# A change to a kernel

A Trainium2 kernel in raw Bass. Each change is traced through the code before it is run; then its result is given, and at the end why.

## The inputs

The reference program's inputs, by name, type and shape:

~~~text
x: float32 [8, 512, 1024]
ctx_512: float32 [8, 512, 256]
L0_ffn_select_weight: float32 [8, 1024, 8]
L0_ffn_select_mean_diff: float32 [8, 1024]
L0_ffn_imp_center: float32 [8]
L0_ffn_imp_slope: float32 [8]
L0_ffn_lora_update: float32 [8, 1024, 8]
L0_ffn_lora_degen: float32 [8, 1024, 8]
L0_ffn_bias_w: float32 [8, 1024]
L0_ffn_debias_w: float32 [8, 1024]
~~~

## The kernel

This version passes the check below. Parts that the changes do not touch are left out, as marked.

~~~python
import concourse.bass as bass
from concourse import mybir
from contextlib import ExitStack
def xattn_ffn(nc: bass.Bass, x, ctx_in, sel_w, sel_mu, imp_center, imp_slope, lora_up, lora_dn,
              bias_w, debias_w, out):
    f32, f16 = mybir.dt.float32, mybir.dt.float16
    ALU = mybir.AluOpType
    ACT = mybir.ActivationFunctionType
    AX = mybir.AxisListType
    P = 128
    B, S, E = x.shape
    CE = ctx_in.shape[2]
    D = 32
    KV = CE // D
    G = E // D // KV
    ST = S // P
    CB = CE // P
    NX, _, NS = sel_w.shape
    EC = E // P
    UNITS = B * KV
    TILES = B * ST
    EPS = 1e-5
    UP = 16.0
    EXP_SCALE = 1.0 / (UP * UP * D ** 0.5)
    SHIFT_UNIT = 4096.0
    NP3 = 3 * D
    STACK = NP3 + 1
    NE = NX * NS
    WC = 2 * NE + NX
    ONE_ROW = 96
    assert NE + NX <= ONE_ROW and G * D == P and S == 512 and NE + NX <= P
    q_scr = nc.dram_tensor("q_split", [B, 2, KV, P, S], f16, kind="Internal").ap()
    k_scr = nc.dram_tensor("k_split", [B, 2, CB, P, S], f16, kind="Internal").ap()
    o_scr = nc.dram_tensor("x_attended", [B, S, G, KV, D], f32, kind="Internal").ap()
    def wait(eng, sem, count):
        if not isinstance(count, int) or count > 0:
            eng.wait_ge(sem, count)
    with ExitStack() as keep:
        sem = lambda name: keep.enter_context(nc.semaphore(name))
        ident = keep.enter_context(nc.sbuf_tensor("ident", [P, P], f32))
        ones = keep.enter_context(nc.sbuf_tensor("ones", [P, P], f32))
        power = keep.enter_context(nc.sbuf_tensor("power", [P, 1], f32))
        consts_set, ident_set = sem("consts_set"), sem("ident_set")
        SLOTS = 4
        q_stack = keep.enter_context(nc.sbuf_tensor("q_stack", [STACK, SLOTS, G, S], f16))
        k_stack = keep.enter_context(nc.sbuf_tensor("k_stack", [STACK, SLOTS, S], f16))
        high_mem = keep.enter_context(nc.sbuf_tensor("high_mem", [P, SLOTS * S], f32))
# ... lines 48 to 51 left out
        rows_set = sem("rows_set")
        def load_unit(sp, u, part="all"):
            b, h, slot = u // KV, u % KV, u % SLOTS
            c, rows = h * D // P, slice(h * D % P, h * D % P + D)
            high = k_scr[b, 0, c, rows]
            if u > 0 and part != "stack":
                sp.dma_start(q_high[:, slot], q_scr[b, 0, h]).then_inc(m_in[slot], 16)
                sp.dma_start(k_high[:, slot], high.unsqueeze(0).to_broadcast([G, D, S])).then_inc(m_in[slot], 16)
            if part == "highs":
                return
            by_group = lambda part: q_scr[b, part, h].rearrange("(g d) s -> d g s", d=D)
            for row, part in enumerate((0, 0, 1)):
                sp.dma_start(q_stack[row * D:(row + 1) * D, slot], by_group(part)).then_inc(s_in[slot], 16)
            for row, part in enumerate((0, 1, 0)):
                sp.dma_start(k_stack[row * D:(row + 1) * D, slot], k_scr[b, part, c, rows]).then_inc(s_in[slot], 16)
        GROUPS, EARLY = 4, 2
        xa_early = [keep.enter_context(nc.sbuf_tensor(f"xa{i}", [P, ST, E], f32)) for i in range(EARLY)]
        t_in = [sem(f"t_in{i}") for i in range(GROUPS * ST)]
        a_tiles = o_scr.rearrange("b (t p) g h d -> (b t) p (g h d)", p=P)
        kb = lambda name, shape: keep.enter_context(nc.sbuf_tensor(name, shape, f32))
# ... lines 72 to 87 left out
        with ExitStack() as own:
            sb = lambda name, shape, dt: own.enter_context(nc.sbuf_tensor(name, shape, dt))
            BANKS, SUMS = 3, 3
# ... lines 91 to 98 left out
            HALF = KV // 2
# ... lines 100 to 103 left out
            Q_PART, K_PART, PRODUCTS = KV * 2 * P, CB * 2 * P, 3 * NX * NS * EC
# ... lines 105 to 111 left out
            UPFRONT = 2 + ST
# ... lines 113 to 121 left out
            psum = own.enter_context(nc.psum_tensor("psum", [P, 8, S], f32))
# ... lines 123 to 130 left out
            stats3 = sb("stats3", [P, 2, 2, 6], f32)
            mv3 = sb("mv3", [P, GROUPS, ST, 2], f32)
            var_eps3 = sb("var_eps3", [P, ST], f32)
            rstd3 = sb("rstd3", [P, GROUPS, ST], f32)
            neg_mr = sb("neg_mr", [P, GROUPS, ST], f32)
            z_sb = sb("z_sb", [P, ST, WC], f32)
            sq = sel_sb[:].rearrange("p n c s -> p (n c s)")[:, 0:ST * NE].rearrange("p (t m) -> p t m", t=ST)
            rows = upd_sb[:].rearrange("p n c s -> p (n c s)")[:, 0:12 * ST * NX].rearrange(
                "p (j t n) -> p j t n", j=12, t=ST)
            y_sq = sb("y_sq", [P, 2, ST], f32)
            top = sb("top", [P, 2, ST], f32)
            z_e = sb("z_e", [P, ST, NX], f32)
            x_scale = sb("x_scale", [P, GROUPS, ST], f32)
            skip_part = sb("skip_part", [P, ST], f32)
            shift_in = [sem("shift_in0"), sem("shift_in1")]
            v_sem = [sem("v_in0"), sem("v_in1")]
            a_out = [sem("a_out0"), sem("a_out1")]
            xo_in, o_scaled = [sem("xo_in0"), sem("xo_in1")], sem("o_scaled")
            max_scored, reduced, max_turned = sem("max_scored"), sem("reduced"), sem("max_turned")
            shift_made, scored, exped, pv_done = sem("shift_made"), sem("scored"), sem("exped"), sem("pv_done")
            front_done, back_done, den_done = sem("front_done"), sem("back_done"), sem("den_done")
            last_sums = sem("last_sums")
            x_in = [sem("x_in0"), sem("x_in1")]
            x_first = [sem(f"x_first{i}") for i in range(UPFRONT)]
            first_in, early_out = sem("first_in"), sem("early_out")
            half_scored, half_reduced = sem("half_scored"), sem("half_reduced")
            stats_done, mv_done, var_ready = sem("stats_done"), sem("mv_done"), sem("var_ready")
            rstd_done, xn_done = sem("rstd_done"), sem("xn_done")
            turned, high_done, low_done = sem("turned"), sem("high_done"), sem("low_done")
            split_out = sem("split_out")
            o_taken, den_taken, inv_made, o_made = sem("o_taken"), sem("den_taken"), sem("inv_made"), sem("o_made")
            t_out = [sem(f"t_out{i}") for i in range(ST)]
            ln_chain, gate_chain = sem("ln_chain"), sem("gate_chain")
            var_ready3, rstd_done3, y_done = sem("var_ready3"), sem("rstd_done3"), sem("y_done")
            y_turned, yT_done, z_done = sem("y_turned"), sem("yT_done"), sem("z_done")
            z_read, e_ready, e_done, mix_done = sem("z_read"), sem("e_ready"), sem("e_done"), sem("mix_done")
            mix_turned, mixT_done, r_done, final = sem("mix_turned"), sem("mixT_done"), sem("r_done"), sem("final")
            block = own.enter_context(nc.Block())
            NSC = ST * G
            AHEAD, HALVED = 2, 2
            LEAD = ST + ST // 2
            live = lambda u: 0 <= u < UNITS
            stored = lambda pairs: 32 * (pairs - 1) if pairs > 1 else 32 * pairs
            maxima_at = lambda u, t: ((u * ST + t + LEAD) // ST, (t + LEAD) % ST)
            FIRST, PIECES = ST + 1, 3
            tile_of = lambda u: (u + AHEAD) // 2 + FIRST
            whole = lambda n: FIRST <= n < TILES
            BEGIN = ((0, 4, 9, 13, NSC), (0, 4, 8, 12, NSC))
            MIDST = ((2, 6, 11, 15), (2, 6, 10, 14))
            NORM_AT = 13
            DOWN_AT, FOLD_AT = ((-AHEAD, ST - 1), (1 - AHEAD, 0)), (1 - AHEAD, ST - 1)
            filled = [("part", n, i) for n in range(FIRST) for i in range(PIECES)]
            for u in range(-AHEAD, UNITS + 2):
                for t in range(ST):
                    scores = [("score", u, n) for n in range(BEGIN[u % 2][t], BEGIN[u % 2][t + 1])] if live(u) else []
                    half = MIDST[u % 2][t] - BEGIN[u % 2][t]
                    if u % 2 == 1 and t < PIECES and whole(tile_of(u)):
                        filled.append(("part", tile_of(u), t))
                    filled += scores[:half]
                    if t == 2 and live(u + 1):
                        filled.append(("max", u + 1, 0))
                    filled += scores[half:]
                    if t == (ST - 1 if u % 2 == 1 else 2) and live(u - 1):
                        filled.append(("den", u - 1, 0))
            KEPT = {"score": 2, "max": 2, "den": (5, 5), "part": 6}
            bank_of, bank_before, free_at, last_in = {}, {}, [0] * BANKS, [None] * BANKS
            for i, use in enumerate(filled):
                bank = min(range(BANKS), key=lambda b: free_at[b])
                if use[0] == "part" and use[1] >= FIRST and use[2] > 0:
                    bank = bank_of["part", use[1], use[2] - 1]
                bank_of[use] = bank
                if last_in[bank] is not None:
                    bank_before[use] = last_in[bank]
                kept = KEPT["den"][use[1] % 2] if use[0] == "den" else KEPT[use[0]]
                free_at[bank], last_in[bank] = max(i, free_at[bank]) + kept + 1, use
            spare = [i for i in range(BANKS) if i != bank_of["den", UNITS - 1, 0]]
            y_ps = s_ps.rearrange("p (t c) s -> p t (c s)", t=2).rearrange("p t (c m) -> p t c m", m=P)
            z_ps = st_ps[:, spare[0]].rearrange("p (t w) -> p t w", t=2)
            mix_ps = st_ps[:, 1 - spare[0]].rearrange("p (t m) -> p t m", t=ST)
            pair = lambda first: psum[:, first:first + 2].rearrange("p a s -> p (a s)")
            r_ps = pair(G + BANKS - 1)
            LAST_R = 6
            SPREAD = {ST * B - LAST_R + i: (r_ps, pair(0), pair(2))[i % 3] for i in range(LAST_R)}
            result_bank = lambda n: SPREAD.get(n, r_ps)
            previous = lambda n: n - 3 if n - 3 in SPREAD else n - 1
            def x_landed(eng, n):
                if n < UPFRONT:
                    eng.wait_ge(x_first[n], 32)
                else:
                    eng.wait_ge(x_in[n % 2], 32 * ((n - UPFRONT) // 2 + 1))
            def steps(eng, body):
                for q in range(B + 1):
                    body(q, q % GROUPS, q < B, q > 0)
            o_tiles = out.rearrange("b (t p) e -> (b t) p e", p=P)
            @block.gpsimd
            def _(pool):
                pool.memset(ident[:], 0.0).then_inc(ident_set, 1)
                pool.memset(ones[:], 1.0).then_inc(consts_set, 1)
                pool.memset(power[:], -0.5).then_inc(consts_set, 1)
                pool.wait_ge(ident_set, 1)
                pool.affine_select(out=ident[:], in_=ident[:], compare_op=ALU.not_equal, fill=1.0,
                                   base=0, pattern=[[-1, P]], channel_multiplier=1
                                   ).then_inc(consts_set, 1)
                def inverse_root(n):
                    k = n % 2
                    wait(pool, var_ready, n + 1)
                    wait(pool, xn_done, n - 1)
                    pool.tensor_tensor(rstd[:, k:k + 1], var_eps[:, k:k + 1], power[:], ALU.pow
                                       ).then_inc(rstd_done, 1)
                    pool.wait_ge(rstd_done, 2 * n + 1)
                    pool.tensor_scalar(neg_mean[:, k:k + 1], mv[:, k, 0:1], rstd[:, k:k + 1], -1.0,
                                       ALU.mult, ALU.mult).then_inc(rstd_done, 1)
                pool.wait_ge(consts_set, 3)
                pool.memset(k_stack[NP3:STACK], SHIFT_UNIT).then_inc(rows_set, 1)
                pool.wait_ge(rows_set, 1)
                for n in range(3):
                    inverse_root(n)
                by_rows = lambda w: w.rearrange("n (p c) s -> p n (c s)", c=EC)
                pool.dma_start(sel_sb[:].rearrange("p n c s -> p n (c s)"), by_rows(sel_w)).then_inc(w_in, 16)
                pool.dma_start(upd_sb[:].rearrange("p n c s -> p n (c s)"), by_rows(lora_up)).then_inc(w_in, 16)
                pool.dma_start(deg_sb[:].rearrange("p n c s -> p n (c s)"), by_rows(lora_dn)).then_inc(w_in, 16)
                inverse_root(3)
                pool.dma_start(mu_sb[:], sel_mu.rearrange("n (p c) -> p n c", c=EC)).then_inc(w_in, 16)
                pool.dma_start(deb_sb[:], debias_w.rearrange("n (p c) -> p n c", c=EC)).then_inc(w_in, 16)
# ... lines 255 to 262 left out
                for n in range(ST, FIRST):
                    inverse_root(n)
                pool.wait_ge(w_in, 80)
                for n, w in enumerate((sel_sb, upd_sb)):
# ... lines 267 to 270 left out
                pool.tensor_scalar(w_all[:, :, 2 * NE:], mu_sb[:].rearrange("p n c -> p c n"), -2.0, None,
                                   ALU.mult).then_inc(prep, 1)
                inverse_root(FIRST)
                for n, (w, m) in enumerate(((sel_sb, mu_sb), (upd_sb, deb_sb))):
                    pool.tensor_tensor(prod[:, n], w[:].rearrange("p n c s -> p n s c"),
                                       m[:].unsqueeze(2).to_broadcast([P, NX, NS, EC]), ALU.mult)
                pool.tensor_scalar(prod[:, 2, :, 1, :], mu_sb[:], -1.0, None, ALU.mult).then_inc(prep, 1)
                pool.wait_ge(prep, 2)
                pool.tensor_tensor(prod[:, 2, :, 0, :], prod[:, 2, :, 1, :], mu_sb[:], ALU.mult).then_inc(prep, 1)
                pool.wait_ge(prep, 3)
                both, mean = prod[:, 0:2].rearrange("p k n s c -> p (k n s) c"), prod[:, 2, :, 0, :]
                for i, width in enumerate((4, 2, 1)):
                    for terms, total in ((both, c_part[:, 0:2 * NE]), (mean, c_part[:, 2 * NE:WC])):
                        sum_to = total.unsqueeze(2) if width == 1 else terms[:, :, 0:width]
                        last = pool.tensor_tensor(sum_to, terms[:, :, 0:width], terms[:, :, width:2 * width], ALU.add)
                    last.then_inc(prep, 1)
                    pool.wait_ge(prep, 4 + i)
                def normalise(u):
                    half, h = u // HALF % 2, u % HALF
                    wait(pool, inv_made, u + 1)
                    wait(pool, o_taken, u + 1)
                    turned_rows = o_t[:, u % 2].rearrange("p (a d) -> p a d", d=D)
                    pool.tensor_tensor(turned_rows, turned_rows,
                                       inv[:, u % 2].unsqueeze(2).to_broadcast([P, S // D, D]),
                                       ALU.mult).then_inc(o_scaled, 1)
                    wait(pool, xo_in[half], 16 * G * HALF * (u // KV + 1))
                    wait(pool, o_scaled, u + 1)
                    pool.tensor_tensor(o_all[:, half, :, h, :], o_all[:, half, :, h, :], turned_rows,
                                       ALU.add).then_inc(o_made, 1)
                def row_root(q, k, t):
                    n = ST * q + t
                    wait(pool, ln_chain, 2 * n + 2)
                    pool.tensor_scalar(var_eps3[:, t:t + 1], mv3[:, k, t, 1:2], EPS, None, ALU.add
                                       ).then_inc(var_ready3, 1)
                    wait(pool, var_ready3, n + 1)
                    pool.tensor_tensor(rstd3[:, k, t:t + 1], var_eps3[:, t:t + 1], power[:],
                                       ALU.pow).then_inc(rstd_done3, 1)
                    wait(pool, rstd_done3, 2 * n + 1)
                    pool.tensor_scalar(neg_mr[:, k, t:t + 1], mv3[:, k, t, 0:1], rstd3[:, k, t:t + 1], -1.0,
                                       ALU.mult, ALU.mult).then_inc(rstd_done3, 1)
                for u in range(-AHEAD, UNITS + 2):
                    if u == UNITS + 1:
                        row_root(1, 1, 0)
                        row_root(1, 1, 1)
                    if 0 <= u - 1 < UNITS - 1:
                        wait(pool, exped, NSC * u)
                        wait(pool, den_done, u - 1)
                        pool.tensor_tensor(sums[:, (2 * u - 1) % SUMS], probs[:, (u - 1) % 2, 2],
                                           probs[:, (u - 1) % 2, 3], ALU.add).then_inc(back_done, 1)
                    if u == UNITS - 1:
                        for t in range(ST):
                            row_root(0, 0, t)
                    if live(u - 2):
                        normalise(u - 2)
                    if u % 2 == 1 and whole(tile_of(u) + 1):
                        inverse_root(tile_of(u) + 1)
                    if 0 <= u < UNITS - 1:
                        wait(pool, exped, NSC * u + NSC // 2)
                        wait(pool, den_done, u - 1)
                        pool.tensor_tensor(sums[:, 2 * u % SUMS], probs[:, u % 2, 0], probs[:, u % 2, 1],
                                           ALU.add).then_inc(front_done, 1)
                for n in range(ST + 2, TILES):
                    row_root(n // ST, n // ST % GROUPS, n % ST)
            @block.sync
            def _(sp):
                def load_x(n):
                    b, t = n // ST, n % ST
                    last_use = n - UPFRONT if n < UPFRONT + 2 else n - 2
                    landed = x_first[n] if n < UPFRONT else x_in[n % 2]
                    if n >= UPFRONT:
                        sp.wait_ge(turned, PIECES * last_use + 1)
                    sp.dma_start(x_tile(n), x[b, t * P:(t + 1) * P, :]).then_inc(landed, 16)
                    sp.dma_start(c_tile(n), ctx_in[b, t * P:(t + 1) * P, :]).then_inc(landed, 16)
                def load_first_highs(pair):
                    last = 2 * pair + 1
                    cols = slice(2 * pair * P, 2 * (pair + 1) * P)
                    sp.wait_ge(high_done, PIECES * last + 2)
                    if pair == 0:
                        sp.dma_start(q_high[:, 0, cols], q_main[:, 0, 0, :]).then_inc(first_in, 16)
                    for g in range(pair, G):
                        sp.dma_start(k_high[g * D:(g + 1) * D, 0, cols], k_parts_of(last)[0:D, 0, 0, :]
                                     ).then_inc(first_in, 16)
                def store_split(n):
                    b, cols = n // ST, slice((n - 1) % ST * P, (n % ST + 1) * P)
                    landed = early_out if n // 2 == 1 else split_out
                    wait(sp, low_done, PIECES * (n + 1))
                    sp.dma_start(q_scr[b, :, :, :, cols].rearrange("l h p s -> p (l h) s"),
                                 q_parts_of(n)[:].rearrange("p l h s -> p (l h) s")).then_inc(landed, 16)
                    sp.dma_start(k_scr[b, :, :, :, cols].rearrange("l h p s -> p (l h) s"),
                                 k_parts_of(n)[:].rearrange("p l h s -> p (l h) s")).then_inc(landed, 16)
                def send_shift(u):
                    wait(sp, shift_made, u + 1)
                    sp.dma_start(q_stack[NP3:STACK, u % SLOTS].rearrange("r g s -> r (g s)"),
                                 shift[:, u % 2, :]).then_inc(shift_in[u % 2], 16)
                def load_v(u):
                    wait(sp, pv_done, ST * (u - 1))
                    sp.dma_start(v_in[:, u % 2], ctx_in[u // KV, :, u % KV * D:(u % KV + 1) * D]
                                 .rearrange("(t p) d -> p t d", p=P)).then_inc(v_sem[u % 2], 16)
                def store_half(u):
                    b, half = u // KV, u // HALF % 2
                    wait(sp, o_made, u + 1)
                    for g in range(G):
                        sp.dma_start(o_scr[b, :, g, half * HALF:(half + 1) * HALF, :]
                                     .rearrange("(a c) h d -> c a (h d)", c=D),
                                     o_all[g * D:(g + 1) * D, half].rearrange("c a h d -> c a (h d)")
                                     ).then_inc(a_out[half], 16)
                def load_addend(j, g):
                    b, half = j // 2, j % 2
                    wait(sp, a_out[half], 64 * b)
                    for h in range(HALF):
                        cols = slice(((half * HALF + h) * G + g) * D, ((half * HALF + h) * G + g + 1) * D)
                        sp.dma_start(o_all[g * D:(g + 1) * D, half, :, h, :],
                                     x[b, :, cols].rearrange("(a c) d -> c a d", c=D)).then_inc(xo_in[half], 16)
# ... lines 384 to 404 left out
                for u in range(-AHEAD, UNITS + 2):
                    n = tile_of(u)
                    if u % 2 == 0 and (n - 1) % 2 == 1 and FIRST <= n - 1 < TILES:
                        store_split(n - 1)
                    if SLOTS <= u + 3 < UNITS:
# ... lines 410 to 412 left out
                        load_unit(sp, u + 3)
                    if live(u) and live(u + 1):
                        load_v(u + 1)
                        send_shift(u + 1)
                    if live(u - 3) and (u - 3) % HALF == HALF - 1:
                        store_half(u - 3)
                    if live(u + 1):
                        for g in ((1,), (2, 3), (), (0,))[u % HALF]:
                            load_addend((u + 1) // HALF, g)
                    if live(u) and u % 2 == 0 and n + 2 < TILES:
                        load_x(n + 2)
                    if u == UNITS - KV:
# ... lines 425 to 432 left out
                def load(q, k, t):
                    n = ST * q + t
                    wait(sp, final, n - GROUPS * ST + 1)
                    for half in range(2):
                        sp.wait_ge(a_out[half], 64 * (q + 1))
                    sp.dma_start(xa[k][:, t, :], a_tiles[n]).then_inc(t_in[ST * k + t], 16)
                def store(q, t):
                    n = ST * q + t
                    sp.wait_ge(final, n + 1)
                    sp.dma_start(o_tiles[n],
                                 x_out[:, t, :]).then_inc(t_out[t], 16)
                def body(q, k, more, before):
                    for t in range(ST):
                        if before:
                            store(q - 1, t)
                        if EARLY < q + GROUPS - 1 < B:
                            load(q + GROUPS - 1, (k + GROUPS - 1) % GROUPS, t)
# ... lines 450 to 463 left out
            def _(pe):
# ... lines 465 to 483 left out
                def score_rows(u, t):
                    if t == 0:
                        pe.wait_ge(m_in[u % SLOTS], 16 * 2 * (u // SLOTS + (u % SLOTS > 0)))
                    wait(pe, reduced, ST * u + t)
                    for g in range(G):
                        rows = slice(g * D, (g + 1) * D)
                        last = pe.matmul(s_ps[:, g, :], q_high[rows, u % SLOTS, t * P:(t + 1) * P],
                                         k_high[rows, u % SLOTS, :], start=True, stop=True)
                    last.then_inc(max_scored, 1)
                def bank_free(*use):
                    what, u, n = bank_before.get(use, ("nothing", 0, 0))
                    if what == "score":
                        pe.wait_ge(exped, NSC * u + n + 1)
                    if what == "max":
                        pe.wait_ge(shift_made, u + 1)
                    if what == "den":
                        pe.wait_ge(den_taken, u + 1)
                    if what == "part":
                        pe.wait_ge(low_done, PIECES * u + n + 1)
                def turn_part(n, i):
                    if i == 0:
                        x_landed(pe, n)
                    else:
                        wait(pe, xn_done, n + 1)
                    bank_free("part", n, i)
                    bank = st_ps[:, bank_of["part", n, i], :]
                    for c in range(CB if i == 0 else KV // 2):
                        src = c_tile(n) if i == 0 else x_tile(n)[:, (i - 1) * E // 2:i * E // 2]
                        last = pe.transpose(bank[:, c * P:(c + 1) * P], src[:, c * P:(c + 1) * P], ident[:])
                    last.then_inc(turned, 1)
                def score_keys(u, begin, end):
                    if begin == 0:
                        wait(pe, s_in[u % SLOTS], 96 * (u // SLOTS + 1))
                        wait(pe, shift_in[u % 2], 16 * (u // 2 + 1))
                    for n in range(begin, end):
                        t, g = n // G, n % G
                        bank_free("score", u, n)
                        for row in range(0, P, D):
                            last = pe.matmul(st_ps[row:row + D, bank_of["score", u, n], :],
                                             k_stack[:, u % SLOTS, t * P + row:t * P + row + D],
                                             q_stack[:, u % SLOTS, g, :], start=True, stop=True)
                        last.then_inc(scored, 1)
                def gather(u, t):
                    if u == 0 and t == 0:
                        pe.wait_ge(cst_done, 1)
                    if t == 0:
                        wait(pe, v_sem[u % 2], 16 * (u // 2 + 1))
                        wait(pe, o_taken, u)
                    wait(pe, exped, NSC * u + G * (t + 1))
                    for g in range(G):
                        last = pe.matmul(o_ps[g * D:(g + 1) * D, :], v_in[:, u % 2, t, :],
                                         probs[:, u % 2, t, g, :], start=(t == 0), stop=(t == ST - 1))
                    last.then_inc(pv_done, 1)
                def first_denominators(u):
                    if u == UNITS - 1:
                        pe.wait_ge(last_sums, 1)
                    else:
                        pe.wait_ge(front_done, u + 1)
                    bank_free("den", u, 0)
                    wait(pe, den_taken, u)
                    for g in range(G):
                        pe.matmul(st_ps[g * D:(g + 1) * D, bank_of["den", u, 0], :], ones[:, 0:D],
                                  sums[:, 2 * u % SUMS, g, :], start=True, stop=False)
                def last_denominators(u):
                    if u == UNITS - 1:
                        pe.wait_ge(last_sums, 2)
                    else:
                        pe.wait_ge(back_done, u + 1)
                    for g in range(G):
                        last = pe.matmul(st_ps[g * D:(g + 1) * D, bank_of["den", u, 0], :], ones[:, 0:D],
                                         sums[:, (2 * u + 1) % SUMS, g, :], start=False, stop=True)
                    last.then_inc(den_done, 1)
                def turn_max(u):
                    wait(pe, reduced, ST * (u + 1))
                    bank_free("max", u, 0)
                    pe.transpose(st_ps[0:G * ST, bank_of["max", u, 0], 0:P], row_max[:, u % 2, :], ident[:]).then_inc(max_turned, 1)
                def turn_down(half):
                    pe.wait_ge(prep, 1)
                    wait(pe, down_copied, half)
                    for i in range(4):
                        last = pe.transpose(o_ps[0:NE, i * P:(i + 1) * P], deg_cols[:, 4 * half + i, :], ident[:])
                    last.then_inc(down_turned, 1)
                def fold_constants():
                    pe.wait_ge(prep, 6)
                    pe.wait_ge(b_in, 48)
                    pe.wait_ge(down_copied, 2)
                    pe.matmul(o_ps[:, 0:WC + 2 * NX], ones[:], c_part[:], start=True, stop=True
                              ).then_inc(folded, 1)
# ... lines 572 to 576 left out
                for u in range(-AHEAD, UNITS + 2):
                    for t in range(ST):
                        if u == -1 and t == 2:
                            turn_max(0)
                        if 0 <= maxima_at(u, t)[0] < HALVED:
                            first_rows(*maxima_at(u, t))
                        elif live(maxima_at(u, t)[0]):
                            score_rows(*maxima_at(u, t))
                        if t == ST - 1 and live(u - 1) and live(u) and u % 2 == 0:
                            last_denominators(u - 1)
                        if t == 0 and live(u - 2) and u % 2 == 0 and u < UNITS:
                            last_denominators(u - 2)
                        if u % 2 == 1 and t < PIECES and whole(tile_of(u)):
                            turn_part(tile_of(u), t)
                        if (u, t) in DOWN_AT:
                            turn_down(DOWN_AT.index((u, t)))
                        if (u, t) == FOLD_AT:
                            fold_constants()
                        if live(u):
                            score_keys(u, BEGIN[u % 2][t], MIDST[u % 2][t])
                        if u == UNITS - 1:
                            score_keys(u, MIDST[u % 2][t], BEGIN[u % 2][t + 1])
                        if t == 0:
                            if live(u - 1):
                                gather(u - 1, ST - 1)
                        elif live(u):
                            gather(u, t - 1)
                        if t == 2 and 0 < u + 1 < UNITS:
                            turn_max(u + 1)
                        if 0 <= u < UNITS - 1:
                            score_keys(u, MIDST[u % 2][t], BEGIN[u % 2][t + 1])
                        if t == (ST - 1 if u % 2 == 1 else 2) and live(u - 1) and live(u):
                            first_denominators(u - 1)
                        if u == UNITS - 1 and t == ST - 1:
                            last_denominators(u - 1)
                def turn(q, t):
                    n = ST * q + t
                    if n == 0:
                        pe.wait_ge(reduced, ST * UNITS)
                    wait(pe, y_done, n + 1)
                    wait(pe, yT_done, n - 1)
                    for c in range(EC):
                        last = pe.transpose(y_ps[:, t % 2, c, :], y[:, t % 2, c:E:EC], ident[:])
                    last.then_inc(y_turned, 1)
                def project(q, t):
                    n = ST * q + t
                    if n == 0:
                        pe.wait_ge(exped, NSC * UNITS)
                        pe.wait_ge(den_taken, UNITS - 1)
                    wait(pe, yT_done, n + 1)
                    if t % 2 == 0:
                        wait(pe, z_read, ST // 2 * q + t // 2)
                    for c in range(EC):
                        last = pe.matmul(z_ps[:, t % 2, 0:WC], yT[:, t % 2, c, :], w_all[:, c, :],
                                         start=(c == 0), stop=(c == EC - 1))
                    last.then_inc(z_done, 1)
                def turn_mix(q):
                    if q == 0:
                        pe.wait_ge(den_taken, UNITS)
                        pe.wait_ge(o_taken, UNITS)
                    wait(pe, mix_done, q + 1)
                    wait(pe, mixT_done, q)
                    for t in range(ST):
                        last = pe.transpose(mix_ps[:, t, :], mix[:, t, :], ident[:])
                    last.then_inc(mix_turned, 1)
                def result(q, t):
                    n = ST * q + t
                    wait(pe, mixT_done, q + 1)
                    if n - 1 in SPREAD and n - 3 not in SPREAD:
                        wait(pe, yT_done, ST * B + n - (ST * B - LAST_R) - 2)
                    else:
                        wait(pe, final, previous(n) + 1)
                    for half in range(2):
                        last = pe.matmul(result_bank(n)[:, half * 512:(half + 1) * 512], mixT[:, t, :],
                                         down[:, half * 512:(half + 1) * 512], start=True, stop=True)
                    last.then_inc(r_done, 1)
# ... lines 653 to 688 left out
            def _(act):
                def copy_down(half):
                    act.wait_ge(down_turned, half + 1)
                    act.activation(down[0:NE, :].rearrange("m (p c) -> m c p", c=EC)[:, 4 * half:4 * half + 4, :],
                                   o_ps[0:NE].rearrange("m (c p) -> m c p", p=P), ACT.Copy
                                   ).then_inc(down_copied, 1)
                def copy_constants():
                    act.wait_ge(folded, 1)
                    act.activation(cst[:], o_ps[:, 0:WC + 2 * NX], ACT.Copy).then_inc(cst_done, 1)
                    act.wait_ge(cst_done, 1)
                    act.activation(neg_slope[:], cst[:, WC + NX:], ACT.Copy, scale=-1.0).then_inc(cst_done, 1)
                def make_shift(u):
                    wait(act, max_turned, u + 1)
                    wait(act, shift_in[u % 2], 16 * (u // 2))
                    act.activation(shift[:, u % 2, :], st_ps[0:G * ST, bank_of["max", u, 0], 0:P], ACT.Copy,
                                   scale=-1.0 / SHIFT_UNIT).then_inc(shift_made, 1)
                def normalise_tile(n):
                    act.wait_ge(rstd_done, 2 * n + 2)
                    act.activation(x_tile(n), x_tile(n), ACT.Identity, scale=rstd[:, n % 2:n % 2 + 1],
                                   bias=neg_mean[:, n % 2:n % 2 + 1]).then_inc(xn_done, 1)
                def high_part(n, i):
                    cols = slice(n % 2 * P, (n % 2 + 1) * P)
                    wait(act, turned, PIECES * n + i + 1)
                    if n % 2 == 0 and i == 0 and n >= ST:
                        act.wait_ge(split_out, stored(n // 2))
                    bank = st_ps[:, bank_of["part", n, i], :]
                    if i == 0:
                        act.activation(k_parts_of(n)[:, 0, :, cols],
# ... lines 717 to 724 left out
                for n in range(FIRST):
# ... lines 726 to 729 left out
                    for i in range(1, PIECES):
                        high_part(n, i)
                def normalise(q, k, t):
                    n = ST * q + t
                    if n == 0:
                        act.wait_ge(split_out, stored(2 * B))
                    wait(act, rstd_done3, 2 * n + 2)
                    wait(act, y_turned, n - 1)
                    act.activation(y[:, t % 2, :].rearrange("p (h g d) -> p h g d", h=KV, g=G),
                                   xa[k][:, t, :].rearrange("p (g h d) -> p h g d", h=KV, g=G),
                                   ACT.Identity, scale=rstd3[:, k, t:t + 1], bias=neg_mr[:, k, t:t + 1]).then_inc(y_done, 1)
                for u in range(-AHEAD, UNITS):
                    tile = tile_of(u)
                    for t in range(ST):
                        if u % 2 == 1 and t < PIECES and whole(tile):
                            high_part(tile, t)
                        if (u, t) in DOWN_AT:
# ... lines 747 to 749 left out
                        if t == ST - 1 and u == -AHEAD:
                            normalise_tile(tile)
                        if live(u):
                            s = u % 2
                            for n in range(BEGIN[u % 2][t], BEGIN[u % 2][t + 1]):
                                keys, g = n // G, n % G
                                if g == 0:
                                    wait(act, pv_done, ST * (u - 2) + keys + 1)
                                    wait(act, front_done if keys < ST // 2 else back_done, u - 1)
                                if n == MIDST[u % 2][2] and live(u + 1):
                                    make_shift(u + 1)
                                if n == NORM_AT and u % 2 == 0 and whole(tile):
                                    normalise_tile(tile)
                                wait(act, scored, NSC * u + n + 1)
                                act.activation(probs[:, s, keys, g, :], st_ps[:, bank_of["score", u, n], :], ACT.Exp,
                                               scale=EXP_SCALE).then_inc(exped, 1)
                        elif t == 2 and live(u + 1):
                            make_shift(u + 1)
                def copy_yT(q, t):
                    n = ST * q + t
                    if n == 0:
                        act.wait_ge(max_scored, ST * UNITS)
                    wait(act, y_turned, n + 1)
                    wait(act, z_done, n - 1)
                    act.activation(yT[:, t % 2], y_ps[:, t % 2], ACT.Copy).then_inc(yT_done, 1)
                def body(q, k, more, before):
                    following = more and not (isinstance(q, int) and q == B - 1)
                    after = (k + 1) % GROUPS
                    if not before:
                        normalise(q, k, 0)
                        normalise(q, k, 1)
                        copy_yT(q, 0)
                        normalise(q, k, 2)
                        copy_yT(q, 1)
                        normalise(q, k, 3)
                        copy_yT(q, 2)
                    if before:
# ... lines 787 to 791 left out
                    if following:
                        normalise(q + 1, after, 0)
                    if more:
                        copy_yT(q, 3)
                    if following:
                        normalise(q + 1, after, 1)
                        copy_yT(q + 1, 0)
                        normalise(q + 1, after, 2)
                    if more:
                        wait(act, e_ready, q + 1)
                        act.activation(z_e[:], rows[:, 7], ACT.Exp).then_inc(e_done, 1)
                    if following:
                        copy_yT(q + 1, 1)
                        normalise(q + 1, after, 3)
                        copy_yT(q + 1, 2)
                steps(act, body)
            @block.vector
            def _(dve):
                def first_largest(u, t):
                    for half in range(2):
                        wait(dve, max_scored if half else half_scored, ST * u + t + 1)
                        dve.reduce_max(row_max[:, u, 2 * half * ST + t:2 * (half + 1) * ST:ST],
                                       s_ps[:, 2 * half:2 * half + 2], AX.X
                                       ).then_inc(reduced if half else half_reduced, 1)
                def largest(u, t):
                    if t == 0:
                        wait(dve, max_turned, u - 1)
                    wait(dve, max_scored, ST * u + t + 1)
                    dve.reduce_max(row_max[:, u % 2, t:G * ST:ST], s_ps[:], AX.X).then_inc(reduced, 1)
                def take_rows(u):
                    wait(dve, pv_done, ST * (u + 1))
                    wait(dve, o_made, u - 1)
                    dve.transpose(o_t[:, u % 2, :], o_ps[:]).then_inc(o_taken, 1)
                def take_denominators(u):
                    wait(dve, den_done, u + 1)
                    wait(dve, inv_made, u)
                    dve.transpose(den_t[:], st_ps[:, bank_of["den", u, 0], :]).then_inc(den_taken, 1)
                def invert(u):
                    wait(dve, den_taken, u + 1)
                    wait(dve, o_made, u - 1)
                    dve.reciprocal(inv[:, u % 2, :], den_t[:, 0:S:D]).then_inc(inv_made, 1)
                def moments(n):
                    first_moments(n)
                    last_moments(n)
                def first_moments(n):
                    x_landed(dve, n)
                    dve.bn_stats(stats[:, n % 2, 0, :], x_tile(n)[:, 0:512])
                def last_moments(n):
                    dve.bn_stats(stats[:, n % 2, 1, :], x_tile(n)[:, 512:1024]).then_inc(stats_done, 1)
                def variance(n):
                    dve.wait_ge(stats_done, n + 1)
                    wait(dve, rstd_done, 2 * (n - 1))
                    dve.bn_aggr(mv[:, n % 2], stats[:, n % 2]).then_inc(mv_done, 1)
                def guard(n):
                    k = n % 2
                    dve.wait_ge(mv_done, n + 1)
                    dve.tensor_scalar_add(var_eps[:, k:k + 1], mv[:, k, 1:2], EPS).then_inc(var_ready, 1)
                def low_part(n, i):
                    cols = slice(n % 2 * P, (n % 2 + 1) * P)
                    dve.wait_ge(high_done, PIECES * n + i + 1)
                    bank = st_ps[:, bank_of["part", n, i], :]
                    if i == 0:
                        dve.scalar_tensor_tensor(out=k_parts_of(n)[:, 1, :, cols],
                                                 in0=bank[:, 0:CE].rearrange("p (c s) -> p c s", s=P), scalar=UP,
                                                 in1=k_parts_of(n)[:, 0, :, cols], op0=ALU.mult, op1=ALU.subtract
                                                 ).then_inc(low_done, 1)
                    else:
                        heads = slice(4 * i - 4, 4 * i)
                        dve.scalar_tensor_tensor(out=q_parts_of(n)[:, 1, heads, cols],
                                                 in0=bank.rearrange("p (c s) -> p c s", s=P), scalar=UP,
                                                 in1=q_parts_of(n)[:, 0, heads, cols], op0=ALU.mult, op1=ALU.subtract
                                                 ).then_inc(low_done, 1)
                def statistics(n):
                    moments(n)
                    variance(n)
                    guard(n)
                for n in range(2):
                    statistics(n)
                for n in range(FIRST):
                    low_part(n, 0)
                    if n + 2 <= FIRST:
                        statistics(n + 2)
                    for i in range(1, PIECES):
                        low_part(n, i)
                LN = 2
                ARGS, GATE = 7, 15
                def row_moments(q, k, t):
                    n, s = ST * q + t, t % 2
                    wait(dve, t_in[ST * k + t], 16 * (q // GROUPS + 1))
                    dve.bn_stats(stats3[:, s, 0, :], xa[k][:, t, 0:512])
                    dve.bn_stats(stats3[:, s, 1, :], xa[k][:, t, 512:1024]).then_inc(ln_chain, 1)
                    dve.wait_ge(ln_chain, LN * n + 1)
                    dve.bn_aggr(mv3[:, k, t, :], stats3[:, s]).then_inc(ln_chain, 1)
                def sum_last(half):
                    u, first = UNITS - 1, 2 * half
                    dve.wait_ge(exped, NSC * u + NSC // 2 * (half + 1))
                    dve.wait_ge(den_done, u - 1 + half)
                    dve.tensor_tensor(sums[:, (2 * u + half) % SUMS], probs[:, u % 2, first], probs[:, u % 2, first + 1],
                                      ALU.add).then_inc(last_sums, 1)
                for u in range(-AHEAD, UNITS + 1):
                    n = tile_of(u)
                    early, late = live(u) and u % 2 == 0 and whole(n + 1), u % 2 == 1 and whole(n)
                    for t in range(ST):
                        if u == 1 - AHEAD and t == 2:
                            statistics(FIRST + 1)
                        if 0 <= maxima_at(u, t)[0] < HALVED:
                            first_largest(*maxima_at(u, t))
                        elif live(maxima_at(u, t)[0]):
                            largest(*maxima_at(u, t))
                        if late and t < PIECES:
                            low_part(n, t)
                        if t == 0 and live(u - 2) and u % 2 == 0:
                            take_denominators(u - 2)
                        if u == UNITS and t == 0:
                            sum_last(1)
                        if t == 0 and live(u - 1):
                            take_rows(u - 1)
                        if t == 1 and live(u - 2):
                            invert(u - 2)
                        if early and t == 0 and u == 0:
                            first_moments(n + 1)
                        if early and t == 1:
                            last_moments(n + 1)
                        if early and t == 2:
                            variance(n + 1)
                            guard(n + 1)
                        if live(u) and u % 2 == 1 and t == ST - 1 and whole(tile_of(u + 1) + 1):
                            first_moments(tile_of(u + 1) + 1)
                        if t == ST - 1 and live(u - 1) and live(u) and u % 2 == 0:
                            take_denominators(u - 1)
                        if u * ST + t in range(ST * UNITS - 6, ST * UNITS - 2):
                            row_moments(0, 0, u * ST + t - (ST * UNITS - 6))
                        if u == UNITS - 1 and t == 2:
                            sum_last(0)
                def read_z(q, pair):
                    n = ST * q + 2 * pair
                    wait(dve, mix_done, q)
                    wait(dve, z_done, n + 2)
                    dve.tensor_tensor(z_sb[:, 2 * pair:2 * pair + 2, :], z_ps[:, :, 0:WC],
                                      cst[:, 0:WC].unsqueeze(1).to_broadcast([P, 2, WC]), ALU.subtract
                                      ).then_inc(z_read, 1)
                row = lambda j: rows[:, j]
                over = lambda v: v.unsqueeze(1).to_broadcast([P, ST, NX])
                each = lambda v: v.unsqueeze(2).to_broadcast([P, ST, NX])
                def linker(q, done):
                    count = [done]
                    def link(ins):
                        count[0] += 1
                        ins.then_inc(gate_chain, 1)
                        dve.wait_ge(gate_chain, GATE * q + count[0])
                    return link, count
                def scores(q, k):
                    link, count = linker(q, 0)
                    dve.wait_ge(z_read, ST // 2 * (q + 1))
                    dve.tensor_tensor(sq[:], z_sb[:, :, 0:NE], z_sb[:, :, 0:NE], ALU.mult)
                    dve.wait_ge(rstd_done3, 2 * ST * (q + 1))
                    link(dve.tensor_tensor(y_sq[:, 0, :], mv3[:, k, :, 1], rstd3[:, k, :], ALU.mult))
                    link(dve.scalar_tensor_tensor(out=y_sq[:, 1, :], in0=y_sq[:, 0, :], scalar=float(E),
                                                  in1=rstd3[:, k, :], op0=ALU.mult, op1=ALU.mult))
                    link(dve.tensor_tensor(row(1), z_sb[:, :, 2 * NE:], each(y_sq[:, 1, :]), ALU.add))
                    dve.reduce_sum(row(2).rearrange("p t n -> p (t n)"),
                                   sq[:].rearrange("p t (n s) -> p (t n) s", n=NX), AX.X)
                    link(dve.reciprocal(row(3), row(1)))
                    link(dve.tensor_tensor(row(4), row(2), row(3), ALU.mult))
                    link(dve.tensor_tensor(row(5), row(4), over(cst[:, WC:WC + NX]), ALU.subtract))
                    link(dve.tensor_tensor(row(6), row(5), over(neg_slope[:]), ALU.mult))
                    dve.tensor_scalar_min(row(7), row(6), 87.0).then_inc(e_ready, 1)
                    assert count[0] == ARGS, count
                def gates(q, k):
                    link, count = linker(q, ARGS)
                    dve.wait_ge(e_done, q + 1)
                    link(dve.tensor_scalar_add(row(8), z_e[:], 1.0))
                    link(dve.reciprocal(row(9), row(8)))
# ... lines 965 to 995 left out
                def body(q, k, more, before):
# ... lines 997 to 1002 left out
                    if not before:
                        take_denominators(UNITS - 1)
                    if following:
                        row_moments(q + 1, after, 1)
# ... lines 1007 to 1028 left out
_INS = ['x', 'ctx_512', 'L0_ffn_select_weight', 'L0_ffn_select_mean_diff', 'L0_ffn_imp_center',
        'L0_ffn_imp_slope', 'L0_ffn_lora_update', 'L0_ffn_lora_degen', 'L0_ffn_bias_w',
        'L0_ffn_debias_w']
def kernel(**inputs):
# ... lines 1033 to 1038 left out
    for name in _INS:
        a = _np.ascontiguousarray(inputs[name])
        arrays[f"in_{name}_dram"] = a
        args.append(nc.dram_tensor(f"in_{name}_dram", a.shape, _mybir.dt.from_np(a.dtype), kind="ExternalInput").ap())
    args.append(nc.dram_tensor("out_0_dram", inputs['x'].shape, _mybir.dt.float32, kind="ExternalOutput").ap())
# ... lines 1044 to 1047 left out
~~~

## The check

Each version is built for the chip and then run in the instruction-level simulator with its race detector on. The run must end, and the outputs must be finite and agree with the reference within bounds. A version can fail by a data race, a semaphore race, a deadlock, NaN or inf, wrong values, a read of memory that it has not written, or a refusal by the build. The simulator fills memory that was never written with NaN and refuses most reads of bytes that still belong to an earlier tile.

## Change 1, to the kernel above

~~~diff
--- before.py
+++ after.py
@@ -177,7 +177,7 @@
             whole = lambda n: FIRST <= n < TILES
             BEGIN = ((0, 4, 9, 13, NSC), (0, 4, 8, 12, NSC))
             MIDST = ((2, 6, 11, 15), (2, 6, 10, 14))
-            NORM_AT = 13
+            NORM_AT, DEN_AT = 13, 1
             DOWN_AT, FOLD_AT = ((-AHEAD, ST - 1), (1 - AHEAD, 0)), (1 - AHEAD, ST - 1)
             filled = [("part", n, i) for n in range(FIRST) for i in range(PIECES)]
             for u in range(-AHEAD, UNITS + 2):
@@ -192,7 +192,7 @@
                     filled += scores[half:]
                     if t == (ST - 1 if u % 2 == 1 else 2) and live(u - 1):
                         filled.append(("den", u - 1, 0))
-            KEPT = {"score": 2, "max": 2, "den": (5, 5), "part": 6}
+            KEPT = {"score": 2, "max": 2, "den": (9, 5), "part": 6}
             bank_of, bank_before, free_at, last_in = {}, {}, [0] * BANKS, [None] * BANKS
             for i, use in enumerate(filled):
                 bank = min(range(BANKS), key=lambda b: free_at[b])
@@ -320,15 +320,15 @@
                     if u == UNITS - 1:
                         for t in range(ST):
                             row_root(0, 0, t)
-                    if live(u - 2):
-                        normalise(u - 2)
-                    if u % 2 == 1 and whole(tile_of(u) + 1):
-                        inverse_root(tile_of(u) + 1)
                     if 0 <= u < UNITS - 1:
                         wait(pool, exped, NSC * u + NSC // 2)
                         wait(pool, den_done, u - 1)
                         pool.tensor_tensor(sums[:, 2 * u % SUMS], probs[:, u % 2, 0], probs[:, u % 2, 1],
                                            ALU.add).then_inc(front_done, 1)
+                    if live(u - 2):
+                        normalise(u - 2)
+                    if u % 2 == 1 and whole(tile_of(u) + 1):
+                        inverse_root(tile_of(u) + 1)
                 for n in range(ST + 2, TILES):
                     row_root(n // ST, n // ST % GROUPS, n % ST)
             @block.sync
@@ -900,19 +900,19 @@
                             largest(*maxima_at(u, t))
                         if late and t < PIECES:
                             low_part(n, t)
-                        if t == 0 and live(u - 2) and u % 2 == 0:
-                            take_denominators(u - 2)
                         if u == UNITS and t == 0:
                             sum_last(1)
                         if t == 0 and live(u - 1):
                             take_rows(u - 1)
-                        if t == 1 and live(u - 2):
+                        if t == DEN_AT and live(u - 2) and u % 2 == 0:
+                            take_denominators(u - 2)
+                        if t == (DEN_AT + 1 if u % 2 == 0 else ST - 1) and live(u - 2):
                             invert(u - 2)
                         if early and t == 0 and u == 0:
                             first_moments(n + 1)
-                        if early and t == 1:
+                        if early and t == 2:
                             last_moments(n + 1)
-                        if early and t == 2:
+                        if late and live(u) and t == 1 and whole(n + 1):
                             variance(n + 1)
                             guard(n + 1)
                         if live(u) and u % 2 == 1 and t == ST - 1 and whole(tile_of(u + 1) + 1):
~~~

### Trace

1. The hunks, in order.
   - `DEN_AT = 1` is a new constant.
   - `KEPT["den"]` goes from (5, 5) to (9, 5). This alters `bank_of`/`bank_before` for the three `st_ps` banks.
   - Pool: the front sum (`sums`, `probs`, `front_done`) moves ahead of `normalise(u - 2)` and `inverse_root`.
   - DVE: `take_denominators(u - 2)` moves from t=0 to t=1, behind `take_rows`. `invert` moves to t=2 (even u) or t=3 (odd u). `last_moments` moves to t=2. `variance`/`guard` move to odd u, t=1.

2. Sizes: EC=8 gives E=1024; `G * D == P` gives G=4, so KV=8 and CE=256. NSC=16, UNITS=8B, FIRST=5.

3. Is `variance` called for the right tile? At even u=0, `first_moments(n + 1)` takes tile 1+5+1=7. At u=1, `tile_of(1)+1` is also 7. For u=2 and 3 it is 8 in both. u=-1 is excluded by `live(u)`, and tile 6 has `statistics(FIRST + 1)`. UNITS is even, so every live even u has a live odd partner and no tile is dropped.

4. Slots of `stats`, `mv`, `var_eps`: `first_moments(8)` at u=1, t=3 uses slot 0, while `variance(7)` at u=1, t=1 uses slot 1. `variance(n)` waits for `rstd_done` 2(n-1), so `inverse_root(n-2)` has finished with `mv` and `var_eps`. `guard(n)` waits for `mv_done`, which puts `bn_aggr` before the next write of that slot.

5. Does `normalise_tile` still get its root? At u=2, n=13, ACT takes tile 7. Pool makes `inverse_root(7)` in iteration 1, from the DVE guard at (1,1). In that iteration Pool first waits for exped 24 and for inv_made 0 (no wait, since u-2=-1 is not live). In u=3 it waits for `invert(1)` at DVE (3,3). That needs PE and ACT only to (3,3), well before ACT's n=13 of u=4. No cycle.

6. Pool reorder: front(u) waits for exped 16u+8 and den_done u-1. ACT's n<8 needs `front_done` u-1 and old `pv_done`, never `normalise(u-2)`. `take_rows(u-1)` at DVE (u,0) needs o_made u-2, which is `normalise(u-3)` in Pool iteration u-1, already ahead of front(u). `take_rows(u)` needs `normalise(u-2)`, but only at DVE (u+1,0). The slot `2u % 3` last held back(u-2), and den_done u-1 covers its PE read. Closed.

7. Can `take_rows` ahead of `take_denominators` lock? At even u, `take_rows(u-1)` waits for PE's gather at (u,0), and DVE's `largest` at (u,1) waits until PE has passed scores 0 to 3. If one of those scores sits in den(u-2)'s bank, PE waits for `den_taken` u-1, and DVE never gets there. The allocation decides.

8. Running `filled`: 15 first parts leave `free_at` at 35, 36, 37 (i=14), far above i, so only differences matter: 0, 1, 2. Unit -1: parts 7, 14, 21 on bank 0, max to bank 1: (21,4,2). After u=0: (27,25,26). In u=1 the parts take bank 1 to 46; scores and max fill banks 2 and 0; s12 to s15 reach (51,49,50). den(0) takes bank 1: 49+10=59. Then u=2: s0 bank 2, s1 bank 0, s2 bank 2, s3 bank 0, s4 bank 2, s5 bank 0, giving (60,59,59); s6 ties to bank 1.

9. So the first reuse is n=6, issued at PE (2,1) after its `score_rows`, when DVE can reach its take. Middle and last units: the other banks lie about 0 to 3 above the minimum at den, since 13 threes outweigh the part bank's 21, and later units without parts are evener. With +10 each other bank takes at least three threes, so scores 0 to 5 stay off it. Closed.

10. Single `den_t`: take(even) at (u,1), invert at (u,2), take(odd) at (u,3), invert at (u+1,3), next take at (u+2,1). `inv_made` and `den_taken` waits match that order. `first_denominators(u-1)` at PE (u,2) needs den_taken u-1, given at (u,1). `invert(u-2)` waits o_made u-3, from Pool iteration u-2.

11. End: at DVE (UNITS,0), `sum_last(1)` needs den_done UNITS-1, issued at PE (UNITS-1,3), and `take_rows` needs the gather at PE (UNITS,0), with no den wait printed before it. take and invert of UNITS-2 follow at t=1 and 2. The tail of PE and DVE is left out in part and unguessed.

12. PSUM overlap: the Trainium skill's page on PSUM says two engines in one bank and quadrant collide. Every reuse listed in `filled` still goes through `bank_free`, whose map is rebuilt from the same order PE issues, and PE ends a den before the next score.

13. No fault was found. The riskiest access is a score in den's bank in unit u, t=0, closed by `"den": (9, 5)`. The forecast is a pass.

Verdict before the run: it passes the check (chance of passing: 89 in 100).

### Result

The version passed the check. It also gave the right result on a Trainium2 chip.

## Why change 1 passed

A near version deadlocked:

~~~text
DeadlockException: Deadlock detected!
simulate(): machine quiescent with 25 timeline(s) still parked — deadlock:
  core 0 I-1290: parked on SemWait { wait: SyncWait { sync_type: semaphore, id: 174, ant_name: Some("low_done"), wait_mode: sem_ge_imm, wait_value: Some(18), wait_reg: None }, receive_overhead_ns: 0 }
  core 0 I-130: parked on SemWait { wait: SyncWait { sync_type: semaphore, id: 169, ant_name: Some("var_ready"), wait_mode: sem_ge_imm, wait_value: Some(7), wait_reg: None }, receive_overhead_ns: 8 }
[cut]
~~~

From that version to this one:

~~~diff
--- before.py
+++ after.py
@@ -913,5 +913,5 @@
                         if early and t == 2:
                             last_moments(n + 1)
-                        if late and t == 1 and whole(n + 1):
+                        if late and live(u) and t == 1 and whole(n + 1):
                             variance(n + 1)
                             guard(n + 1)
~~~

The riskiest place is u = -1, because `late` is already true there. `u % 2 == 1` holds for -1, `tile_of(-1)` is 5, and `whole(n + 1)` holds for tile 6 in the run version. Up to that point `statistics` has run for tiles 0 to 5, so `stats_done` can reach 6. Tile 6 gets its moments only from `statistics(FIRST + 1)` at t = 2 of that unit.

Without `live(u)`, `variance(6)` at t = 1 waits for `stats_done` 7. The Vector queue then holds its own producer behind that wait. The printed message fits this. `var_ready` 7 is the wait of `inverse_root(6)`, which `guard(6)` never serves. `low_done` 18 needs `low_part(5, 2)` at t = 2, while `low_part(5, 1)` has brought it to 17. The Vector engine's own parked wait is likely in the cut lines. `live(u)` removes this call.

From u = 1 on, `variance(7)` follows the `last_moments(7)` of u = 0. The Trainium skill's page on PSUM calls the VectorE queue strict FIFO: an in-order queue cannot pass a wait whose increment it issues later.

The moved take is safe too: in unit 2 the den bank is first reused by score 6, after the point where `largest` at (2, 1) can be served.

The trace in hindsight. The forecast was right. Step 3 decided it: it paired `first_moments` with `variance` tile by tile and saw that `live(u)` excludes u = -1, where `statistics(FIRST + 1)` serves tile 6. Two details in it are inexact, without changing the verdict. Step 9 says 13 threes, but in unit 1 it takes 14 (s0 to s12 and the max, of 17 in the unit) before the part bank is the lowest again. Step 12 says the map follows the order PE issues, but at u = -1, t = 2 PE issues `turn_max(0)` before `turn_part(5, 2)`, while `filled` lists them the other way round; they use different banks, so nothing follows from it.

Recounted: `free_at` differences (21,4,2), (27,25,26), (51,49,50), den at 59, first reuse at score 6; `stats_done` 6 before u = -1.

Step 9 estimated the later units, and step 11 stopped at left-out tail lines. The pass settles both for the simulated run, and the right result on the chip agrees. With the old den value of 5, score 4 would come first in unit 2, still at (2, 1); whether other units would hold is not run.

To carry over. When a consumer is moved to another trip of a software-pipelined loop, check the warm-up trips with negative unit numbers, where a parity test can also hold, and count whether the semaphore it waits for is already reached by earlier work on the same queue.
